# A change to a kernel

A Trainium2 kernel in raw Bass. Each change is traced through the code before it is run; then its result is given, and at the end why.

## The inputs

From the reference program:

~~~python
kernel_name = 'mk_gnn_resnorm_d2_gnn_r16_554ca6'
~~~

The reference program's inputs, by name, type and shape:

~~~text
x: float32 [6250, 256]
src: int32 [100000]
dst: int32 [100000]
edge_type_3: int32 [100000]
node_type_4: int32 [6250]
L0_gnn_W: float32 [256, 256]
L1_gnn_W_Q: float32 [3, 4, 8, 32, 32]
L1_gnn_W_K: float32 [3, 4, 8, 32, 32]
L1_gnn_W_V: float32 [3, 4, 8, 32, 32]
L1_gnn_W_E: float32 [3, 3, 8, 32, 32]
L1_gnn_mu: float32 [3, 8, 3]
L1_gnn_Wo: float32 [3, 256, 256]
L1_gnn_bo: float32 [3, 256]
L1_gnn_ln1_g: float32 [3, 256]
L1_gnn_ln1_b: float32 [3, 256]
L1_gnn_ln2_g: float32 [3, 256]
L1_gnn_ln2_b: float32 [3, 256]
L1_gnn_w1: float32 [3, 256, 1024]
L1_gnn_b1: float32 [3, 1024]
L1_gnn_w2: float32 [3, 1024, 256]
L1_gnn_b2: float32 [3, 256]
L1_gnn_out_g: float32 [256]
L1_gnn_out_b: float32 [256]
~~~

## The kernel

This version passes the check below. Parts that the changes do not touch are left out, as marked.

~~~python
import concourse.bass as bass
from concourse import mybir
from contextlib import ExitStack
F32 = mybir.dt.float32
I32 = mybir.dt.int32
BF16 = mybir.dt.bfloat16
U8 = mybir.dt.uint8
ALU = mybir.AluOpType
ACT = mybir.ActivationFunctionType
AX = mybir.AxisListType
PE_ENGINE = mybir.EngineType.PE
DVE_ENGINE = mybir.EngineType.DVE
ACT_ENGINE = mybir.EngineType.Activation
P = 128
N, E, D = 6250, 100000, 256
LAYERS, HEADS, HD = 3, 8, 32
NODE_TYPES, EDGE_TYPES = 4, 3
HIDDEN = 4 * D
WINDOWS = 50
# ... lines 20 to 23 left out
TILES = 16
DUOS = TILES // 2
NT = 832
BLOCKS = NT // TILES
PAIRS = NT // 2
RING = 16
# ... lines 30 to 33 left out
TURN_BANKS, IOTA_BANK = 2, 2
assert E // P + WINDOWS <= NT and N <= TYPE_STEP and NPAD < NOWHERE and NT % (2 * TILES) == 0 and TURNS % 2 == 0 and ROUNDS == TURNS
CHUNKS = -(-(NT + 1) // P)
# ... lines 37 to 42 left out
UROW = HEADS * UHEAD
# ... lines 44 to 48 left out
MARKS = CHUNKS * P // TILES
LOT = 8
LOT_DUOS = LOT // 2
# ... lines 52 to 60 left out
def need(eng, sem, value):
    if isinstance(value, int) and value <= 0:
        return
    eng.wait_ge(sem, value)
# ... lines 65 to 69 left out
def end_phase(nc, sems):
    engines = (nc.sync, nc.scalar, nc.vector, nc.tensor)
    for k, s in enumerate(sems):
# ... lines 73 to 85 left out
def reciprocal_sqrt(v, value, root, bits, half, done, count):
    at = [count]
    def then(inst):
        at[0] += 1
        inst.then_inc(done, 1)
        v.wait_ge(done, at[0])
# ... lines 92 to 99 left out
def constants(nc, g):
    with ExitStack() as ctx:
# ... lines 102 to 108 left out
        loaded = ctx.enter_context(nc.semaphore("const_loaded"))
        turned = ctx.enter_context(nc.semaphore("const_turned"))
        whole = N // P
        with nc.Block() as block:
# ... lines 113 to 120 left out
            def _(t):
                t.wait_ge(made, 6)
                t.wait_ge(masks, 3)
                t.transpose(g.ps[:, 0, 0:WINDOWS], type_rows_f[:], g.ident[0:WINDOWS, 0:WINDOWS]).then_inc(turned, 1)
            @block.gpsimd
            def _(pool):
                nc.gpsimd.memset(g.ident[:], 0.0).then_inc(made, 1)
# ... lines 128 to 131 left out
                nc.gpsimd.affine_select(out=g.tile_hot[:], in_=g.tile_hot[:], compare_op=ALU.is_ge, fill=0.0,
                                        base=0, pattern=[[-HEADS, TILES]], channel_multiplier=1).then_inc(made, 1)
# ... lines 134 to 138 left out
                nc.gpsimd.iota(diff[:], [[-1, P]], P, 1).then_inc(made, 1)
            @block.vector
            def _(v):
# ... lines 142 to 147 left out
                v.tensor_single_scalar(diff[:], diff[:], HEADS - 1, ALU.bitwise_and).then_inc(masks, 1)
                v.wait_ge(masks, 1)
                v.tensor_single_scalar(g.same_head[:], diff[:], 0, ALU.is_equal).then_inc(masks, 1)
                v.tensor_scalar(g.minus_ident[:], g.ident[:], -1.0, None, ALU.mult)
                v.tensor_copy(g.ident_b[:], g.ident[:])
# ... lines 153 to 157 left out
                for k in range(NODE_TYPES):
                    v.tensor_scalar(g.type_hot[:, :, k], type_col[:], float(k), None, ALU.is_equal)
        end_phase(nc, [made, masks, cleared, loaded, turned])
def index_tiles(nc, g):
    with ExitStack() as ctx:
        def sb(name, shape, dt=F32):
            return ctx.enter_context(nc.sbuf_tensor(name, shape, dt))
        def sem(name):
            s = ctx.enter_context(nc.semaphore(name))
            sems.append(s)
            return s
        sems = []
# ... lines 170 to 178 stand in the diff
        limit_col = sb("ix_limit_col", [P, 1])
        tile_iota = sb("ix_tile_iota", [P, CHUNKS])
        low = sb("ix_low", [P, CHUNKS, WINDOWS])
        first = sb("ix_first", [P, 1])
        probe = sb("ix_probe", [P, 1], I32)
        probed_rows = sb("ix_probed_rows", [P, P], I32)
# ... lines 185 to 187 left out
        end_col = sb("ix_end_col", [P, 1])
        end_diag = sb("ix_end_diag", [P, WINDOWS])
        work = sb("ix_work", [P, 12, WINDOWS])
        ints = sb("ix_ints", [P, WINDOWS], I32)
        mask = sb("ix_mask", [P, CHUNKS, WINDOWS])
# ... lines 193 to 199 stand in the diff
        listed = sb("ix_listed", [P, CHUNKS, 2 * P])
# ... lines 201 to 224 stand in the diff
        low_ready, low_counted, probe_ready, probed, end_ready, end_spread = (
            sem("ix_low_ready"), sem("ix_low_counted"), sem("ix_probe_ready"), g.probed, sem("ix_end_ready"),
            sem("ix_end_spread"))
        vec, base_ready, wdiag_ready, wrow_spread, wrow_copied = (
            sem("ix_vec"), sem("ix_base_ready"), sem("ix_wdiag_ready"), sem("ix_wrow_spread"), sem("ix_wrow_copied"))
# ... lines 230 to 244 stand in the diff
        tail = E // P - full * P
        rest = E % P
        with nc.Block() as block:
            @block.sync
            def _(sp):
                for a, src in enumerate((g.dst, g.src, g.edge_type)):
                    done = loaded if a == 0 else loaded_rest
                    sp.dma_start(raw[:, a, 0:full, :], src[0:full * P * P].rearrange("(c s e) -> s c e", c=full, s=P)).then_inc(done, 16)
                    if a == 0:
                        sp.wait_ge(cleared, 2)
                    sp.dma_start(raw[0:tail, a, full, :], src[full * P * P:E - rest].rearrange("(s e) -> s e", e=P)).then_inc(done, 16)
                    sp.dma_start(raw[tail:tail + 1, a, full, 0:rest], src[E - rest:E].rearrange("(s e) -> s e", s=1)).then_inc(done, 16)
                sp.wait_ge(loaded, 48)
                sp.dma_start(g.dst_d.rearrange("(c s) e -> s c e", s=P), raw[:, 0]).then_inc(rowed, 16)
                sp.wait_ge(packed, 1)
                sp.dma_start(g.pack_d[:, 0:P].rearrange("(c s) e -> s c e", s=P), pack[:]).then_inc(tabled, 16)
                sp.dma_start(g.pack_d[0:P - 1, P:2 * P], pack[1:P, 0, :]).then_inc(tabled, 16)
                sp.dma_start(g.pack_d[P - 1:(CHUNKS - 1) * P + P - 1, P:2 * P].rearrange("(c s) e -> s c e", s=P),
                             pack[:, 1:CHUNKS, :]).then_inc(tabled, 16)
# ... lines 264 to 275 left out
                sp.dma_start(g.key_d.rearrange("(c p) e -> p c e", p=P), key_row[:]).then_inc(stored, 16)
# ... lines 277 to 279 left out
            def _(pool):
                nc.gpsimd.iota(raw[:, 1, full, :], [[1, P]], 0, 0).then_inc(cleared, 1)
                nc.gpsimd.iota(limit_row[:], [[P, WINDOWS]], P, 0, allow_small_or_imprecise_dtypes=True)
                nc.gpsimd.iota(limit_col[:], [[0, 1]], P, P, allow_small_or_imprecise_dtypes=True)
                nc.gpsimd.iota(tile_iota[:], [[P, CHUNKS]], 0, 1, allow_small_or_imprecise_dtypes=True).then_inc(iotas, 1)
                pool.wait_ge(rowed, 16)
                pool.wait_ge(probe_ready, 1)
                nc.gpsimd.indirect_dma_start(probed_rows[:], None, g.dst_d, bass.IndirectOffsetOnAxis(probe[:], 0)).then_inc(probed, 16)
                pool.wait_ge(tabled, 48)
                pool.wait_ge(base_ready, 1)
# ... lines 290 to 296 stand in the diff
                    for j in range(2):
                        fetch_source(nc, g, n, j, g.idx_x[:, 2 * n + j:2 * n + j + 1])
            @block.tensor
            def _(t):
                t.wait_ge(low_ready, 1)
                for c in range(CHUNKS):
                    mm = t.matmul(ps[0:WINDOWS, 0, K_COL], low[:, c, :], g.ones[:, 0:1], start=c == 0, stop=c == CHUNKS - 1)
                mm.then_inc(low_counted, 1)
# ... lines 305 to 307 left out
                for c in range(CHUNKS):
                    mm = t.matmul(ps[:, 4 + c // 4, (c % 4) * P:(c % 4 + 1) * P], g.ones[:], wdiag[:, c, :], start=True, stop=True)
                mm.then_inc(wrow_spread, 1)
                for c in range(CHUNKS):
                    t.wait_ge(place_ready, c + 1)
# ... lines 313 to 341 stand in the diff
                    tr.then_inc(idx_turned, 1)
            @block.scalar
# ... lines 344 to 354 stand in the diff
                act.wait_ge(x_in, 16 * (-(-whole // (2 * CHUNK)) + 1))
                act.wait_ge(scales_ready, 1)
                for k in range(1, WINDOWS // CHUNK, 2):
                    for w in range(k * CHUNK, (k + 1) * CHUNK):
                        d = act.activation(x_rows[:, w, :], x_rows[:, w, :], ACT.Copy, scale=g.dis[:, w:w + 1])
                    d.then_inc(scaled_too, 1)
                act.wait_ge(idx_turned, 2)
                act.copy(g.idx_kv[:, 0:512], ps[:, 2, :])
                act.copy(g.idx_kv[:, 512:NT], ps[:, 3, 0:NT - 512])
            @block.vector
            def _(v):
                steps = [0]
                def then(inst):
                    steps[0] += 1
                    inst.then_inc(vec, 1)
                    v.wait_ge(vec, steps[0])
# ... lines 371 to 382 stand in the diff
                shape = [P, CHUNKS, WINDOWS]
                v.tensor_tensor(low[:], sample_f[:, :, None].to_broadcast(shape), limit_row[:, None, :].to_broadcast(shape),
                                ALU.is_lt).then_inc(low_ready, 1)
                v.tensor_single_scalar(low_bits[:], raw[:, 0], P - 1, ALU.bitwise_and)
                v.wait_ge(loaded_rest, 96)
                then(v.scalar_tensor_tensor(out=pack[:], in0=raw[:, 2], scalar=float(TYPE_STEP), in1=raw[:, 1], op0=ALU.mult, op1=ALU.add))
                v.scalar_tensor_tensor(out=pack[:], in0=pack[:], scalar=float(P), in1=low_bits[:], op0=ALU.mult, op1=ALU.add).then_inc(packed, 1)
# ... lines 390 to 396 left out
                then(v.scalar_tensor_tensor(out=end_col[:], in0=first[:], scalar=float(P), in1=count_col[:], op0=ALU.mult, op1=ALU.add))
                v.tensor_scalar(end_diag[:], g.ident[:, 0:WINDOWS], end_col[:], None, ALU.mult).then_inc(end_ready, 1)
# ... lines 399 to 421 left out
                v.tensor_single_scalar(base_row[:], base[:], 7, ALU.arith_shift_right).then_inc(base_ready, 1)
# ... lines 423 to 427 left out
                v.tensor_scalar(tv[:, WIN_P], tv[:, WIN], float(P), None, ALU.mult)
                then(v.tensor_scalar(tv[:, BEYOND], tile_iota[:], float(NT), None, ALU.is_ge))
                then(v.tensor_tensor(tv[:, WIN_NEXT], tv[:, WIN], tv[:, BEYOND], ALU.add))
                for c in range(CHUNKS):
                    d = v.tensor_scalar(wdiag[:, c, :], g.ident[:], tv[:, WIN_NEXT, c:c + 1], None, ALU.mult)
                d.then_inc(wdiag_ready, 1)
                for c in range(CHUNKS):
                    v.tensor_scalar(spare[:, c, :], g.iota[:], tv[:, LIVE, c:c + 1], float(4 * P), ALU.is_ge, ALU.mult)
                v.wait_ge(listed_in, 16 * CHUNKS)
                for k, shift in enumerate(SHIFTS):
                    width = P + shift - 1
                    then(v.copy_predicated(listed[:, :, 0:width], shift_bits[:, k, :, None].to_broadcast([P, CHUNKS, width]),
                                           listed[:, :, shift:shift + width]))
                then(v.tensor_copy(unpacked[:], listed[:, :, 0:P]))
                then(v.tensor_single_scalar(low_bits[:], unpacked[:], P - 1, ALU.bitwise_and))
                for c in range(CHUNKS):
                    v.tensor_tensor(place[:, c, :], low_bits[:, c, :], spare[:, c, :], ALU.add).then_inc(place_ready, 1)
# ... lines 445 to 476 stand in the diff
                then(v.tensor_scalar(work[:, SAFE], work[:, DEG], 1.0, None, ALU.max))
                reciprocal_sqrt(v, work[:, SAFE], work[:, ROOT], ints[:], work[:, HALF], vec, steps[0])
                steps[0] += RSQRT_SIGNALS
                v.scalar_tensor_tensor(out=g.dis[:], in0=work[:, DEG], scalar=0.0, in1=work[:, ROOT],
                                       op0=ALU.is_gt, op1=ALU.mult).then_inc(scales_ready, 1)
                v.wait_ge(scales_ready, 1)
                v.wait_ge(x_in, 16 * (-(-whole // (2 * CHUNK)) + 1))
                for k in range(0, WINDOWS // CHUNK, 2):
                    rows = x_rows[:, k * CHUNK:(k + 1) * CHUNK, :]
                    v.tensor_tensor(rows, rows, g.dis[:, k * CHUNK:(k + 1) * CHUNK, None].to_broadcast([P, CHUNK, D]),
                                    ALU.mult).then_inc(scaled, 1)
                then(v.tensor_tensor(spare[:], place[:], tv[:, WIN_P, :, None].to_broadcast([P, CHUNKS, P]), ALU.add))
                then(v.scalar_tensor_tensor(out=key_row[:], in0=spare[:], scalar=1.0, in1=valid[:], op0=ALU.add, op1=ALU.mult))
                v.tensor_scalar(key_row[:], key_row[:], -1.0, None, ALU.add).then_inc(key_row_ready, 1)
                v.memset(g.before[:, 0:1], 1.0)
                v.tensor_scalar(g.before[:, 1:BLOCKS], wrow[:, TILES - 1:NT - 1:TILES], -float(P), 1.0, ALU.mult, ALU.add)
                OWN, NEXT, LAST = range(3)
                def banks(of):
# ... lines 495 to 552 left out
                then(v.tensor_scalar(marks[:, START_W], marks[:, START_W], 1.0, None, ALU.add))
                then(v.scalar_tensor_tensor(out=marks[:, END_W], in0=marks[:, START_W], scalar=-float(ZERO_ROW),
                                            in1=marks[:, GOES_ON], op0=ALU.add, op1=ALU.mult))
                pairs = g.tab[0:1, 0:2 * BLOCKS].rearrange("p (b c) -> p b c", c=2)
                v.tensor_scalar(pairs[:, :, 0], marks[0:1, START_W, 0:BLOCKS], float(UROW), None, ALU.mult)
                v.tensor_scalar(pairs[:, :, 1], marks[0:1, END_W, 0:BLOCKS], float(ZERO_ROW), float(UROW), ALU.add, ALU.mult)
                first_bank = SUM_BANK * 512
                own, following, previous = bank_row[:, OWN], bank_row[:, NEXT], bank_row[:, LAST]
                banks(wrow[:])
# ... lines 562 to 565 left out
                then(v.memset(row_tmp[:], 0.0))
                banks(stretch)
                table(g.tab, LOTS, WORDS, 32, 0, 2 * LAG_Q, wrow, UROW, 2 * UROW)
                table(g.tab, LOTS, WORDS, 32, LOT, 2 * LAG_SUM, own, 512, first_bank)
                table(g.tab, LOTS, WORDS, 32, 2 * LOT, 2 * LAG_SUM, following, 512, first_bank)
# ... lines 571 to 577 stand in the diff
        bass.IndirectOffsetOnAxis(index, 0)).then_inc(g.landed[k], 16)
def gather_tiles(nc, pool, idx, used, fetch, first=0):
    for n in range(first, PAIRS):
        for sem in used:
            need_apart(pool, sem, n - RING + 1)
        for j in range(2):
            fetch(n % RING, j, idx[:, 2 * n + j:2 * n + j + 1])
GCN_EVAC = 3
BRING = 4
def gcn_edges(nc, g):
    with ExitStack() as ctx:
        def sb(name, shape, dt=F32):
            return ctx.enter_context(nc.sbuf_tensor(name, shape, dt))
        def sem(name):
            s = ctx.enter_context(nc.semaphore(name))
            sems.append(s)
            return s
        sems = []
        rows = g.gcn_rows
        hot = sb("gc_hot", [P, RING, 2, P])
# ... lines 598 to 619 left out
        with nc.Block() as block:
            @block.sync
            def _(sp):
                def load_keys(i):
                    for b in range(2):
                        tiles = g.key_d[bass.ds(2 * TILES * i + TILES * b, TILES), :]
                        sp.dma_start(kt[:, b, :], tiles[:, None, :].to_broadcast([TILES, HEADS, P])).then_inc(keys_in[b], 16)
# ... lines 627 to 634 left out
                def turn(i, last=False):
                    store_hots(i, 0)
                    need_apart(sp, rec_ready, i + 1)
                    sp.dma_start(g.rec_d[bass.ds(2 * i, 2)].rearrange("b p r -> p b r"), rec[:]).then_inc(stored, 16)
# ... lines 639 to 656 left out
            def _(act):
                def evacuate(n, j, words, w):
                    source, dest = flat[:, bass.ds(words[w], D)], g.sums[:, bass.ds(words[LOT + w], D)]
# ... lines 660 to 663 left out
                    act.copy(dest, source).then_inc(evacuated, 1)
                def turn(i, last=False):
                    for k in range(2 if last else RING):
# ... lines 667 to 672 left out
                        if not last:
# ... lines 674 to 678 left out
                            act.copy(hot_b[:, k % BRING], hot[:, k]).then_inc(hot_b_made, 1)
                            act.copy(hot8[:, b, u, :], hot[:, k].rearrange("p j n -> p (j n)")).then_inc(hot8_made, 1)
# ... lines 681 to 688 left out
            def _(t):
# ... lines 690 to 693 left out
                def turn(i):
                    for k in range(RING):
# ... lines 696 to 699 left out
                        at = [flat[:, bass.ds(words[2 * (k % LOT_DUOS) + j], D)] for j in range(2)]
# ... lines 701 to 705 left out
                        for j in range(2):
                            mm = t.matmul(g.ps[:, k % TURN_BANKS, j * P:(j + 1) * P], hot_b[:, k % BRING, j, :], g.ident_b[:],
                                          start=True, stop=True)
                        mm.then_inc(hot_b_turned, 1)
                        t.wait_ge(g.landed[k], 32 * i + 32)
                        for j in range(2):
                            mm = t.matmul(at[j], hot[:, k, j, :], rows[:, (2 * k + j) * D:(2 * k + j + 1) * D],
                                          start=False, stop=True, skip_group_check=True)
                            if j == 1:
                                mm.then_inc(summed, 1)
# ... lines 716 to 728 left out
            def _(v):
# ... lines 730 to 773 left out
                def make_hot(i, k):
                    n = RING * i + k
                    if k == 0:
                        need(v, hot_ready, n)
                        v.tensor_copy(place[:], g.minus_place[:, bass.ds(2 * RING * i, 2 * RING)]).then_inc(placed, 1)
# ... lines 779 to 781 left out
                    v.tensor_tensor(hot[:, k], minus_iota[:, None, :].to_broadcast([P, 2, P]),
                                    place[:, 2 * k:2 * k + 2, None].to_broadcast([P, 2, P]),
                                    ALU.is_equal).then_inc(hot_ready, 1)
                def copy_columns(i, k):
                    b, u = divmod(k, DUOS)
                    v.wait_ge(summed, RING * i + k + 1)
# ... lines 788 to 822 left out
def row_scales(v, s, rows, done, count):
# ... lines 824 to 827 left out
    of = slice(rows[0], rows[-1] + 1)
    v.wait_ge(done, count + 2)
    v.tensor_scalar(s.var[:, of], s.mom[:, of, 1], EPS, None, ALU.add).then_inc(done, 1)
# ... lines 831 to 885 left out
def gcn_nodes(nc, g):
    with ExitStack() as ctx:
        def sb(name, shape, dt=F32):
            return ctx.enter_context(nc.sbuf_tensor(name, shape, dt))
        def sem(name):
            s = ctx.enter_context(nc.semaphore(name))
            sems.append(s)
            return s
# ... lines 894 to 897 left out
        at = sb("gn_at", [P, 2, 2, 2, P])
# ... lines 899 to 901 left out
        scaled, turned, copied, mixed, added, vec, scales_ready, normed, normed_too, stored = (
            sem("gn_scaled"), sem("gn_turned"), sem("gn_copied"), sem("gn_mixed"), sem("gn_added"), sem("gn_vec"),
            sem("gn_scales_ready"), sem("gn_normed"), sem("gn_normed_too"), sem("gn_stored"))
        MIX_BANKS, PER_BATCH, LAG_NORM = 4, BATCH // 2, 7
        SHARED = STEPS - 3
        ps = g.ps
        pj = Projection(nc, g, 0, sb, sem, 6)
        pj.rows = lambda n, b: y[:, bass.ds(n, 1)].rearrange("p a c -> p (a c)")
        with nc.Block() as block:
            @block.sync
            def _(sp):
                sp.dma_start(w[:], g.gcn_w.rearrange("(c k) n -> k c n", c=2)).then_inc(w_in, 16)
                for k in range(BATCHES):
                    some = batch_of(k)
                    sp.dma_start(y[:, some[0]:some[-1] + 1], windows_in(g.x_d, some)).then_inc(x_in[k], 16)
                pj.load_weights(sp)
                for k in range(BATCHES):
                    some = batch_of(k)
# ... lines 920 to 922 left out
                    for dram in (g.x_d, g.x1_d):
                        sp.dma_start(windows_in(dram, some), y[:, some[0]:some[-1] + 1]).then_inc(stored, 16)
# ... lines 925 to 927 left out
            def _(t):
                def turn(n):
                    t.wait_ge(scaled, n + 1)
                    need(t, copied, n - 1)
                    for q in range(2 * windows_of(n)):
                        tr = t.transpose(ps[:, n % 2, q * P:(q + 1) * P], a[:, n % 2, q // 2, (q % 2) * P:(q % 2 + 1) * P],
                                         g.ident[:])
                    tr.then_inc(turned, 1)
                def mix(n):
                    t.wait_ge(copied, n + 1)
                    need(t, added, n - MIX_BANKS + 1)
                    for k in range(windows_of(n)):
                        for c in range(2):
                            mm = t.matmul(ps[:, 2 + n % MIX_BANKS, k * D:(k + 1) * D], at[:, n % 2, k, c, :], w[:, c, :],
                                          start=c == 0, stop=c == 1)
                    mm.then_inc(mixed, 1)
# ... lines 944 to 957 left out
            def _(act):
                def scale(n):
                    need(act, turned, n - 1)
                    for k, win in enumerate(step_of(n)):
                        d = act.activation(a[:, n % 2, k], g.sums[:, UROW * (win + 1):UROW * (win + 1) + D], ACT.Copy,
                                           scale=g.dis[:, win:win + 1])
                    d.then_inc(scaled, 1)
                def copy(n):
                    act.wait_ge(turned, n + 1)
                    need(act, mixed, n - 1)
                    width = 2 * windows_of(n) * P
                    act.copy(at[:, n % 2].rearrange("p w c n -> p (w c n)")[:, 0:width], ps[:, n % 2, 0:width]).then_inc(copied, 1)
                def normalize(n):
                    batch = n // PER_BATCH
                    act.wait_ge(scales_ready, batch + 1)
                    for win in step_of(n):
                        at_scale = win % BATCH
                        d = act.activation(y[:, win], y[:, win], ACT.Identity, bias=m.shift[:, batch % 2, at_scale:at_scale + 1],
                                           scale=m.rstd[:, batch % 2, at_scale:at_scale + 1])
# ... lines 977 to 1015 left out
            def _(v):
# ... lines 1017 to 1041 left out
                v.wait_ge(scales_ready, BATCHES)
# ... lines 1043 to 1051 left out
class Projection:
# ... lines 1053 to 1056 left out
        def sb(name, shape):
            return stage_sb(name + ("_next" if weight_bank == 3 else ""), shape)
# ... lines 1059 to 1077 left out
    def load_weights(self, sp):
        g, of = self.g, bass.ds(self.layer, 1)
        for t in range(NODE_TYPES):
            sp.dma_start(self.wk[t * HD:(t + 1) * HD, :, :], g.w_k[of, t].rearrange("a h d e -> (a d) h e")).then_inc(self.k_in, 16)
        sp.dma_start(self.we[:], g.w_e[of].rearrange("a t h m e -> (a m) t h e")).then_inc(self.k_in, 16)
        sp.dma_start(self.mu[:].rearrange("p h t -> p (h t)"),
                     g.mu[of].rearrange("a h t -> a (h t)").to_broadcast([P, HEADS * EDGE_TYPES])).then_inc(self.k_in, 16)
        for t in range(NODE_TYPES):
            rows = slice(t * HD, (t + 1) * HD)
            for dram, dest in ((g.w_q, self.w[rows, :, 0, :]), (g.w_v, self.w[rows, :, 1, :])):
                sp.dma_start(dest, dram[of, t].rearrange("a h d e -> (a d) h e")).then_inc(self.w_in, 16)
    def store_all(self, sp):
        g = self.g
        def store(i, both=True):
            for b in range(2 if both else 1):
                n = 2 * i + b
                sp.wait_ge(self.out_k, n + 1)
                rows = g.tab_d[:, bass.ds(P * n, P), :].rearrange("t p c -> p t c")
                sp.dma_start(rows[:, :, 0:D], self.ks[:, b].rearrange("p t h e -> p t (h e)")).then_inc(self.stored[b], 16)
# ... lines 1097 to 1105 left out
    def turn_weights(self, t):
        t.wait_ge(self.k_in, 16 * (NODE_TYPES + 2))
        for h in range(HEADS):
            tr = t.transpose(self.g.ps[0:HD, self.weight_bank + h // 4, (h % 4) * P:(h % 4 + 1) * P], self.wk[:, h, :], self.g.ident[:])
        tr.then_inc(self.kt_turned, 1)
    def mix_weights(self, t):
        t.wait_ge(self.kt_copied, 1)
        for h in range(HEADS):
            mm = t.matmul(self.g.ps[:, self.weight_bank + h // 4, (h % 4) * EDGE_TYPES * HD:(h % 4 + 1) * EDGE_TYPES * HD],
                          self.wkt[:, h, :], self.we[:, :, h, :], start=True, stop=True)
        mm.then_inc(self.w_mixed, 1)
    def turn(self, t, n, b):
        t.wait_ge(self.masked, n + 1)
        need(t, self.copied, n)
        for h in range(HEADS):
            tr = t.transpose(self.g.ps[:, h // 4, (h % 4) * P:(h % 4 + 1) * P],
                             self.xm[:, b, h].rearrange("p t d -> p (t d)"), self.g.ident[:])
        tr.then_inc(self.turned, 1)
    def mix(self, t, n, b):
# ... lines 1125 to 1127 left out
        for k, heads in enumerate(self.BANK_HEADS):
            for h in heads:
                mm = t.matmul(self.bank(b, k)[:, h - heads[0]], self.xmt[:, b, h, :], self.w[:, h], start=True, stop=True)
# ... lines 1131 to 1150 left out
    def copy(self, act, n, b):
        act.wait_ge(self.turned, n + 1)
        need(act, self.mixed, n - 1)
        act.copy(self.xmt[:, b].rearrange("p (k h) n -> p k (h n)", k=2), self.g.ps[:, 0:2, :]).then_inc(self.copied, 1)
# ... lines 1155 to 1205 left out
HRING = 4
WRING = 4
# ... lines 1208 to 1210 left out
class NodeWeights:
    def __init__(self, nc, ctx, tag):
        def sb(name, shape):
            return ctx.enter_context(nc.sbuf_tensor(name + tag, shape, F32))
# ... lines 1215 to 1218 left out
        self.rows = sb("nw_rows", [P, 6, D])
        self.loaded = ctx.enter_context(nc.semaphore("nw_loaded"))
def attention_edges(nc, g, layer, nw):
    with ExitStack() as ctx:
        def sb(name, shape, dt=F32):
            return ctx.enter_context(nc.sbuf_tensor(name + g.tag, shape, dt))
        def sem(name):
            s = ctx.enter_context(nc.semaphore(name))
            sems.append(s)
            return s
# ... lines 1229 to 1232 left out
        hot = sb("at_hot", [P, HRING, 2, P])
# ... lines 1234 to 1259 left out
        ps = g.ps
        flat = ps[:].rearrange("p b c -> p (b c)")
        SOFT_BANK, WEIGHT_BANK, Q_BANKS = 3, 2, 2
# ... lines 1263 to 1272 left out
        def steps(i, emit):
            for k in range(RING):
                def at(lag, k=k):
# ... lines 1276 to 1280 left out
        def soft_block(i, k, stage, back=1):
# ... lines 1282 to 1295 left out
        with nc.Block() as block:
# ... lines 1297 to 1340 left out
            def _(act):
                def evacuate(n, j, words, w, first_of_block=None):
                    source, dest = flat[:, bass.ds(words[w], UROW)], g.sums[:, bass.ds(words[LOT + w], UROW)]
# ... lines 1344 to 1391 left out
            def _(t):
# ... lines 1393 to 1396 left out
                def emit(k, at, i, words):
# ... lines 1398 to 1400 left out
                    if now := at(LAG_SUM):
# ... lines 1402 to 1408 left out
                        for j in range(2):
                            mm = t.matmul(own[j], hot[:, slot % HRING, j, :], wv[:, slot % WRING, j, :],
# ... lines 1411 to 1434 left out
                    if now := at(LAG_Q):
# ... lines 1436 to 1441 left out
                        for j in range(2):
                            mm = t.matmul(ps[:, slot % Q_BANKS, j * D:(j + 1) * D], hot_t[:, slot % HRING, j, :], q_rows[j],
# ... lines 1444 to 1570 left out
def attention_nodes(nc, g, layer, nw, following=None):
    with ExitStack() as ctx:
        def sb(name, shape, dt=F32):
            return ctx.enter_context(nc.sbuf_tensor(name + g.tag, shape, dt))
        def sem(name):
            s = ctx.enter_context(nc.semaphore(name))
            sems.append(s)
            return s
        sems = []
        wo, w1, w2, b1_row, rows, w_in = nw.wo, nw.w1, nw.w2, nw.b1_row, nw.rows, nw.loaded
# ... lines 1581 to 1583 left out
        some = sb("an_some", [P, 2, 2, HEADS])
        part = sb("an_part", [P, 2, 2, HEADS])
        a = sb("an_a", [P, 2, 2, D])
        at = sb("an_at", [P, 2, 2, P])
# ... lines 1588 to 1595 left out
        peeled, after = (4, 3) if last else (2, 2)
# ... lines 1597 to 1613 left out
        ps = g.ps
# ... lines 1615 to 1634 left out
        with nc.Block() as block:
# ... lines 1636 to 1672 left out
            def _(t):
# ... lines 1674 to 1676 left out
                def emit(n, b, i):
                    if real(n):
                        t.wait_ge(averaged, n + 1)
                        need(t, a_copied, n)
                        for q in range(2 * windows_of(n)):
                            tr = t.transpose(ps[:, 0, q * P:(q + 1) * P], a[:, b, q // 2, (q % 2) * P:(q % 2 + 1) * P], g.ident[:])
                        tr.then_inc(a_turned, 1)
                    if real(n - 2):
                        t.wait_ge(activated, HC * (n - 1) - 2)
                        need(t, vec2, CHAIN2 * (n - 3) + 1)
                        for w in range(windows_of(n - 2) if isinstance(n, int) else 2):
                            for c in range(HC):
                                if w == 0 and c == HC - 2:
                                    t.wait_ge(activated, HC * (n - 1))
                                mm = t.matmul(ps[:, 7, w * D:(w + 1) * D], ht[:, c, w * P:(w + 1) * P], w2[:, c, :],
                                              start=c == 0, stop=c == HC - 1)
                        mm.then_inc(fed, 1)
                    if real(n - 1):
# ... lines 1695 to 1697 left out
                        for c in range(2):
                            for w in range(wins):
                                q = 2 * c + w
                                tr = t.transpose(ps[:, 2, q * P:(q + 1) * P], x1[:, 1 - b, w, c * P:(c + 1) * P], g.ident[:])
                        tr.then_inc(x1_turned, 1)
                    if real(n):
                        t.wait_ge(a_copied, n + 1)
                        need(t, vec1, CHAIN1 * (n - 1) + 1)
                        for w in range(windows_of(n)):
                            for c in range(2):
                                mm = t.matmul(ps[:, 1, w * D:(w + 1) * D], at[:, w, c, :], wo[:, c, :], start=c == 0, stop=c == 1)
                        mm.then_inc(attended, 1)
                    if real(n - 1):
# ... lines 1711 to 1713 left out
                        for f in range(HC):
                            if f % 2 == 0:
                                need(t, activated, HC * (n - 2) + f + 2)
                            for c in range(2):
                                mm = t.matmul(ps[:, 3 + f // 2, (f % 2) * 2 * P:(f % 2 * 2 + wins) * P],
# ... lines 1719 to 1941 left out
        def sb(name, shape, dt=F32):
            return ctx.enter_context(nc.sbuf_tensor(name, shape, dt))
        g.ps = ctx.enter_context(nc.psum_tensor("ps", [P, 8, 512], F32))
        g.ident = sb("ident", [P, P])
        g.minus_ident = sb("minus_ident", [P, P])
        g.iota = sb("iota", [P, P])
# ... lines 1948 to 1961 left out
        with nc.sbuf_tensor("before", [P, BLOCKS], F32) as g.before, \
                nc.sbuf_tensor("minus_iota", [P, P], F32) as g.minus_iota, \
                nc.sbuf_tensor("minus_place", [P, CHUNKS * P], F32) as g.minus_place, \
# ... lines 1965 to 1996 left out
~~~

## The check

Each version is built for the chip and then run in the instruction-level simulator with its race detector on. The run must end, and the outputs must be finite and agree with the reference within bounds. A version can fail by a data race, a semaphore race, a deadlock, NaN or inf, wrong values, a read of memory that it has not written, or a refusal by the build. The simulator fills memory that was never written with NaN and refuses most reads of bytes that still belong to an earlier tile. The race detector takes semaphore waits and drains, with what follows from them, as order. Queue order serves between TensorE's matmuls and transposes, except in the row-tile case below; on another engine it does not order a compute instruction's write after an earlier compute instruction's read, whatever the distance. It also counts as data races, when nothing orders them, two engines on one PSUM bank and 32-partition quadrant, reads included; two matmuls from different row tiles of one tiling mode into one bank and quadrant; and two Pool instructions in which different Q7 cores both read or both write the same 16 partitions, the cores being counted from each operand's start partition. A wait on an engine's compute instruction covers its earlier compute instructions. Most reads of SBUF or PSUM bytes last written under another tensor's name are refused, padding included.

## Change 1, to the kernel above

~~~diff
--- before.py
+++ after.py
@@ -170,9 +170,13 @@
         lists = CHUNKS * P
         CHUNK = 5
         SHIFTS = (64, 32, 16, 8, 4, 2, 1)
-        HIST = 2 * TILES
+        HIGH, LOW = 32, 4
+        SETS = (range(0, 4), range(4, CHUNKS))
         raw = sb("ix_raw", [P, 3, CHUNKS, P], I32)
-        pack = sb("ix_pack", [P, CHUNKS, P])
+        MARK_WORDS = 9 * MARKS
+        room = sb("ix_room", [P, 7 * lists + MARK_WORDS])
+        pack, wdiag, kv_f, key_row = (room[:, k * lists:(k + 1) * lists].rearrange("p (c e) -> p c e", e=P) for k in range(4))
+        row_tmp = room[:, 4 * lists:5 * lists]
         low_bits = sb("ix_low_bits", [P, CHUNKS, P], I32)
         sample_f = sb("ix_sample_f", [P, CHUNKS])
         limit_row = sb("ix_limit_row", [P, WINDOWS])
@@ -193,7 +197,6 @@
         window_hot = sb("ix_window_hot", [P, CHUNKS, WINDOWS])
         tv = sb("ix_tile_values", [P, 8, CHUNKS])
         base = sb("ix_base", [P, CHUNKS], I32)
-        wdiag = sb("ix_wdiag", [P, CHUNKS, P])
         wrow = sb("ix_wrow", [P, CHUNKS * P])
         shift_bits = sb("ix_shift_bits", [P, len(SHIFTS), CHUNKS], I32)
         base_row = sb("ix_base_row", [P, CHUNKS], I32)
@@ -201,24 +204,22 @@
         unpacked = sb("ix_unpacked", [P, CHUNKS, P], I32)
         type_i = sb("ix_type_i", [P, CHUNKS, P], I32)
         src_f = sb("ix_src_f", [P, CHUNKS, P])
-        kv_f = sb("ix_kv_f", [P, CHUNKS, P])
         spare = sb("ix_spare", [P, CHUNKS, P])
         place = sb("ix_place", [P, CHUNKS, P])
         valid = sb("ix_valid", [P, CHUNKS, P])
-        key_row = sb("ix_key_row", [P, CHUNKS, P])
-        ones_b = sb("ix_ones_b", [P, 2], BF16)
-        hot = g.gcn_rows[:, 0:P * HIST].bitcast(BF16).rearrange("p (b n u) -> p b n u", b=2, n=P)
-        minus_nodes = g.gcn_rows[:, P * HIST:P * HIST * 3 // 2].bitcast(BF16).rearrange("p (n u) -> p n u", n=P)
-        minus_place_b = sb("ix_minus_place_b", [P, CHUNKS * P], BF16)
-        free = sb("ix_free", [P, 2 * CHUNKS * P + 9 * MARKS])
-        deg_cols = sb("ix_deg_cols", [P, CHUNKS * P])
-        deg_rows = g.gcn_rows[:, P * HIST * 3 // 2:P * HIST * 3 // 2 + CHUNKS * P]
+        part_b = sb("ix_part_b", [P, 2, lists], BF16)
+        place_i = raw[:].rearrange("p a c e -> p (a c e)")[:, 0:lists]
+        low_hot = raw[:].rearrange("p a c e -> p (a c e)")[:, lists:3 * lists].bitcast(BF16).rearrange("p (l t) -> p l t", l=LOW)
+        part_i = listed[:].rearrange("p c e -> p (c e)").bitcast(I32).rearrange("p (k t) -> p k t", k=2)
+        high_hots = (g.gcn_rows[:].bitcast(BF16).rearrange("p (h t) -> p h t", h=HIGH),
+                     room[:, 0:HIGH * 3 * P // 2].bitcast(BF16).rearrange("p (h t) -> p h t", h=HIGH))
+        counts = g.gcn_rows[:, 0:8 * P].rearrange("p (k l s) -> p k l s", k=2, l=LOW)
+        tile_degs = g.gcn_rows[:, 8 * P:16 * P].rearrange("p (k c h l) -> p k c h l", k=2, c=4, h=HIGH)
         row_int = low_bits[:].rearrange("p c e -> p (c e)")
         stretch, past = (listed[:].rearrange("p c e -> p (c e)")[:, k * lists:(k + 1) * lists] for k in range(2))
-        where = free[:, 0:2 * lists].rearrange("p (k t) -> p k t", k=2)
-        marks = free[:, 2 * lists:2 * lists + 9 * MARKS].rearrange("p (m b) -> p m b", m=9)
+        where = room[:, 5 * lists:7 * lists].rearrange("p (k t) -> p k t", k=2)
+        marks = room[:, 7 * lists:7 * lists + MARK_WORDS].rearrange("p (m b) -> p m b", m=9)
         bank_row = raw[:].rearrange("p a c e -> p a (c e)").bitcast(F32)
-        row_tmp = deg_cols
         cleared, iotas, loaded, loaded_rest, packed, tabled, rowed = (
             sem("ix_cleared"), sem("ix_iotas"), sem("ix_loaded"), sem("ix_loaded_rest"), sem("ix_packed"),
             sem("ix_tabled"), sem("ix_rowed"))
@@ -230,15 +231,29 @@
         listed_in, place_ready, place_turned, minus_ready, kv_ready, idx_turned = (
             g.listed_in, sem("ix_place_ready"), sem("ix_place_turned"), sem("ix_minus_ready"), sem("ix_kv_ready"),
             sem("ix_idx_turned"))
-        nodes_ready, hot_made, hot_used, degs_copied = (
-            sem("ix_nodes_ready"), sem("ix_hot_made"), sem("ix_hot_used"), sem("ix_degs_copied"))
-        deg_turned, deg_rows_ready, deg_ready, scales_ready = (
-            sem("ix_deg_turned"), sem("ix_deg_rows_ready"), sem("ix_deg_ready"), sem("ix_scales_ready"))
+        parted, low_made, high_made, counted, cut_out, cut_last = (
+            sem("ix_parted"), sem("ix_low_made"), sem("ix_high_made"), sem("ix_counted"), sem("ix_cut_out"),
+            sem("ix_cut_last"))
+        deg_turned, deg_rows_ready, deg_rows_last, deg_ready, scales_ready = (
+            sem("ix_deg_turned"), sem("ix_deg_rows_ready"), sem("ix_deg_rows_last"), sem("ix_deg_ready"),
+            sem("ix_scales_ready"))
         xs_stored, idx_x_ready = sem("ix_xs_stored"), sem("ix_idx_x_ready")
         x_in, scaled, scaled_too, key_row_ready, stored = (
             sem("ix_x_in"), sem("ix_scaled"), sem("ix_scaled_too"), sem("ix_key_row_ready"), sem("ix_stored"))
         ps = g.ps
         K_COL, END_AT, DEG_AT = slice(0, 1), slice(64, 64 + WINDOWS), slice(128, 128 + WINDOWS)
+        SET_BANK, TURN_BANK = (4, 0), (4, 5)
+        def tile_counts(k, tile):
+            at = SET_BANK[k] * 512 + tile * 4 * LOW
+            return ps[:].rearrange("p b c -> p (b c)")[0:len(SETS[k]) * HIGH, at:at + len(SETS[k]) * LOW]
+        def own_counts(k, c):
+            rows = slice(c * HIGH, (c + 1) * HIGH)
+            banks = ps[rows, SET_BANK[k]:SET_BANK[k] + 4, :].rearrange("p b (s u) -> p (b s) u", u=4 * LOW)
+            return (counts[rows, k].rearrange("p l s -> p s l"), banks[:, :, c * LOW:(c + 1) * LOW])
+        def turned_counts(k):
+            many = len(SETS[k])
+            source = ps[:, TURN_BANK[k], :].rearrange("p (l c h) -> p l c h", l=LOW, c=4)[:, :, 0:many, :]
+            return tile_degs[:, k, 0:many].rearrange("p c h l -> p l (c h)"), source.rearrange("p l c h -> p l (c h)")
         x_rows = g.sums[:, 0:WINDOWS * D].rearrange("p (w c) -> p w c", c=D)
         whole = N // P
         full = E // P // P
@@ -290,7 +305,6 @@
                 for c in range(CHUNKS):
                     nc.gpsimd.indirect_dma_start(listed[:, c, :], None, g.pack_d[0:E // P + 1, :],
                                                  bass.IndirectOffsetOnAxis(base_row[:, c:c + 1], 0)).then_inc(listed_in, 16)
-                pool.wait_ge(hot_used, NT // HIST)
                 pool.wait_ge(idx_x_ready, 1)
                 pool.wait_ge(xs_stored, 16 * (WINDOWS // CHUNK))
                 for n in range(AHEAD):
@@ -313,29 +327,34 @@
                     tr = t.transpose(ps[:, 2 + c // 4, (c % 4) * P:(c % 4 + 1) * P], place[:, c, :], g.ident[:])
                     if c in (3, CHUNKS - 1):
                         tr.then_inc(place_turned, 1)
-                def histogram(r, b):
-                    t.wait_ge(hot_made, r + 1)
-                    need(t, degs_copied, r - 1)
-                    for u in range(HIST):
-                        mm = t.matmul(ps[:, (1, 6)[b], u:u + 1], hot[:, b, :, u], ones_b[:, 0:1], start=True, stop=True)
-                    mm.then_inc(hot_used, 1)
-                histogram(0, 0)
-                histogram(1, 1)
-                with t.Fori(1, NT // HIST // 2) as i:
-                    histogram(2 * i, 0)
-                    histogram(2 * i + 1, 1)
-                t.wait_ge(degs_copied, NT // HIST)
+                t.wait_ge(minus_ready, 4)
+                t.wait_ge(parted, 2)
                 t.wait_ge(wrow_copied, 1)
+                t.wait_ge(low_made, 1)
+                for k, some in enumerate(SETS):
+                    t.wait_ge(high_made, k + 1)
+                    chunks = slice(some[0], some[-1] + 1)
+                    highs = high_hots[k].rearrange("p h (c s) -> p c h s", s=P)
+                    lows = low_hot.rearrange("p l (c s) -> p c l s", s=P)[:, chunks]
+                    for tile in range(P):
+                        mm = t.matmul(tile_counts(k, tile), highs[:, :, :, tile], lows[:, :, :, tile], start=True, stop=True)
+                    mm.then_inc(counted, 1)
+                for k, some in enumerate(SETS):
+                    t.wait_ge(cut_out, (4, 6)[k])
+                    if k == 1:
+                        t.wait_ge(cut_last, 1)
+                    rows = len(some) * HIGH
+                    for low_part in range(LOW):
+                        tr = t.transpose(ps[:, TURN_BANK[k], low_part * P:low_part * P + rows],
+                                         counts[0:rows, k, low_part, :], g.ident[0:rows, 0:rows])
+                    tr.then_inc(deg_turned, 1)
+                t.wait_ge(deg_rows_ready, 1)
+                t.wait_ge(deg_rows_last, 1)
                 for c in range(CHUNKS):
-                    tr = t.transpose(ps[:, 4 + c // 4, (c % 4) * P:(c % 4 + 1) * P], deg_cols[:, c * P:(c + 1) * P], g.ident[:])
-                tr.then_inc(deg_turned, 1)
-                t.wait_ge(deg_rows_ready, 1)
-                for c in range(CHUNKS):
-                    mm = t.matmul(ps[:, 0, DEG_AT], deg_rows[:, c * P:(c + 1) * P], window_hot[:, c, :],
+                    mm = t.matmul(ps[:, 0, DEG_AT], tile_degs[:, c // 4, c % 4].rearrange("p h l -> p (h l)"), window_hot[:, c, :],
                                   start=c == 0, stop=c == CHUNKS - 1)
                 mm.then_inc(deg_ready, 1)
                 t.wait_ge(kv_ready, 1)
-                t.wait_ge(minus_ready, 4)
                 for rows, bank in ((src_f, 6), (kv_f, 2)):
                     for c in range(CHUNKS):
                         tr = t.transpose(ps[:, bank + c // 4, (c % 4) * P:(c % 4 + 1) * P], rows[:, c, :], g.ident[:])
@@ -344,11 +363,15 @@
             def _(act):
                 for k, (start, stop) in enumerate(((0, 512), (512, lists))):
                     act.wait_ge(place_turned, k + 1)
-                    act.activation(minus_place_b[:, start:stop], ps[:, 2 + k, 0:stop - start], ACT.Copy, scale=-1.0).then_inc(minus_ready, 1)
-                    act.activation(g.minus_place[:, start:stop], ps[:, 2 + k, 0:stop - start], ACT.Copy, scale=-1.0).then_inc(minus_ready, 1)
+                    act.activation(g.minus_place[:, start:stop], ps[:, 2 + k, 0:stop - start], ACT.Copy, scale=-1.0).then_inc(minus_ready, 2)
+                act.wait_ge(counted, 1)
+                for c in range(4):
+                    act.copy(*own_counts(0, c)).then_inc(cut_out, 1)
+                act.wait_ge(counted, 2)
+                for c in range(2):
+                    act.copy(*own_counts(1, c)).then_inc(cut_out, 1)
                 act.wait_ge(deg_turned, 1)
-                act.copy(deg_rows[:, 0:512], ps[:, 4, :])
-                act.copy(deg_rows[:, 512:lists], ps[:, 5, 0:lists - 512]).then_inc(deg_rows_ready, 1)
+                act.copy(*turned_counts(0)).then_inc(deg_rows_ready, 1)
                 act.wait_ge(idx_turned, 1)
                 act.copy(g.idx_x[:, 0:512], ps[:, 6, :])
                 act.copy(g.idx_x[:, 512:NT], ps[:, 7, 0:NT - 512]).then_inc(idx_x_ready, 1)
@@ -371,12 +394,9 @@
                 v.memset(raw[:, 0, full, :], NOWHERE)
                 v.memset(raw[:, 2, full, :], 0).then_inc(cleared, 1)
                 v.memset(first[:], 0.0)
-                v.memset(ones_b[:], 1.0)
                 v.memset(g.tab[:], 0)
                 v.memset(g.gcn_tab[:], 0)
-                v.memset(deg_cols[:], 0.0)
                 v.tensor_scalar(g.minus_iota[:], g.iota[:], -1.0, None, ALU.mult)
-                v.tensor_scalar(minus_nodes, g.iota[:, :, None].to_broadcast([P, P, HIST]), -1.0, None, ALU.mult).then_inc(nodes_ready, 1)
                 v.wait_ge(iotas, 1)
                 v.wait_ge(loaded, 48)
                 then(v.tensor_copy(sample_f[:], raw[:, 0, :, 0]))
@@ -445,32 +465,34 @@
                 v.wait_ge(wrow_spread, 1)
                 v.tensor_copy(wrow[:], ps[:, 4:6, :].rearrange("p b c -> p (b c)")[:, 0:lists]).then_inc(wrow_copied, 1)
                 v.wait_ge(wrow_copied, 1)
-                def hots(r, b):
-                    need(v, hot_used, r - 1)
-                    tiles = minus_place_b[:, bass.ds(HIST * r, HIST)]
-                    v.tensor_tensor(hot[:, b], tiles[:, None, :].to_broadcast([P, P, HIST]), minus_nodes,
-                                    ALU.is_equal).then_inc(hot_made, 1)
-                def degs(r, b):
-                    v.wait_ge(hot_used, r + 1)
-                    v.tensor_copy(deg_cols[:, bass.ds(HIST * r, HIST)], ps[:, (1, 6)[b], 0:HIST]).then_inc(degs_copied, 1)
-                v.wait_ge(minus_ready, 4)
-                v.wait_ge(nodes_ready, 1)
-                hots(0, 0)
-                hots(1, 1)
-                degs(0, 0)
-                with v.Fori(1, NT // HIST // 2) as i:
-                    hots(2 * i, 0)
-                    degs(2 * i - 1, 1)
-                    hots(2 * i + 1, 1)
-                    degs(2 * i, 0)
-                degs(NT // HIST - 1, 1)
+                for k, (start, stop) in enumerate(((0, 512), (512, lists))):
+                    v.wait_ge(place_turned, k + 1)
+                    v.tensor_copy(place_i[:, start:stop], ps[:, 2 + k, 0:stop - start]).then_inc(parted, 1)
+                v.wait_ge(parted, 2)
+                v.tensor_single_scalar(part_i[:, 0], place_i, LOW - 1, ALU.bitwise_and).then_inc(parted, 1)
+                v.tensor_single_scalar(part_i[:, 1], place_i, LOW.bit_length() - 1, ALU.arith_shift_right).then_inc(parted, 1)
+                v.wait_ge(parted, 4)
+                v.tensor_copy(part_b[:], part_i).then_inc(parted, 1)
+                v.wait_ge(parted, 5)
+                for low_part in range(LOW):
+                    d = v.tensor_single_scalar(low_hot[:, low_part], part_b[:, 0], float(low_part), ALU.is_equal)
+                d.then_inc(low_made, 1)
+                for k, some in enumerate(SETS):
+                    of = slice(some[0] * P, (some[-1] + 1) * P)
+                    for high in range(HIGH):
+                        d = v.tensor_single_scalar(high_hots[k][:, high], part_b[:, 1, of], float(high), ALU.is_equal)
+                    d.then_inc(high_made, 1)
                 v.tensor_scalar(valid[:], place[:], float(P), None, ALU.is_lt)
                 then(v.tensor_single_scalar(unpacked[:], unpacked[:], 7, ALU.arith_shift_right))
                 v.tensor_single_scalar(type_i[:], unpacked[:], TYPE_STEP.bit_length() - 1, ALU.arith_shift_right)
                 then(v.tensor_single_scalar(low_bits[:], unpacked[:], TYPE_STEP - 1, ALU.bitwise_and))
                 then(v.tensor_copy(src_f[:], low_bits[:]))
+                v.wait_ge(counted, 2)
+                v.tensor_copy(*own_counts(1, 2)).then_inc(cut_last, 1)
                 v.scalar_tensor_tensor(out=kv_f[:], in0=type_i[:], scalar=float(FILLED * P), in1=src_f[:], op0=ALU.mult,
                                        op1=ALU.add).then_inc(kv_ready, 1)
+                v.wait_ge(deg_turned, 2)
+                v.tensor_copy(*turned_counts(1)).then_inc(deg_rows_last, 1)
                 DEG, SAFE, ROOT, HALF = 7, 8, 9, 10
                 v.wait_ge(deg_ready, 1)
                 then(v.tensor_copy(work[:, DEG], ps[:, 0, DEG_AT]))
@@ -571,7 +593,7 @@
                 table(g.tab, LOTS, WORDS, 64, 0, LAG_EVAC, previous, 512, first_bank)
                 table(g.tab, LOTS, WORDS, 64, LOT, LAG_EVAC, where[:, 0], UROW, UNREAD_ROW * UROW)
         end_phase(nc, sems)
-AHEAD = 10
+AHEAD = RING
 def fetch_source(nc, g, k, j, index):
     nc.gpsimd.indirect_dma_start(
         g.gcn_rows[:, (2 * k + j) * D:(2 * k + j + 1) * D], None, g.xs_d,
~~~

### Trace

1. The hunks, in order.
- Buffers: HIST goes; HIGH=32, LOW=4 and SETS (chunks 0–3 and 4–6) come. `room` holds pack, wdiag, kv_f, key_row, row_tmp, `where` and marks.
- Separate pack, wdiag, kv_f, key_row, ones_b, minus_place_b, free and deg_cols go.
- Semaphores: hot_made, hot_used, degs_copied and nodes_ready become parted, low_made, high_made, counted, cut_out, cut_last and deg_rows_last. View helpers name banks 4–7 and 0–3, then turn banks 4 and 5.
- Pool: the `hot_used` wait goes.
- Tensor: 128 matmuls per set, then transposes, then degree matmuls.
- Scalar: one negated copy per half of place, incrementing minus_ready by 2, then the cut copies.
- Vector setup: four fills go.
- Vector body: copies place from PSUM, splits it, and builds one-hots.
- AHEAD: 10 becomes RING.

2. Sizes. CHUNKS = ceil(833/128) = 7, lists = 896, MARKS = 56, MARK_WORDS = 504, so room has 6776 words. `high_hots[1]` takes 32*3*128/2 = 6144 words, which is 12288 bf16 = 32*384. `high_hots[0]` needs 32*512/2 = 8192 words; gcn_rows holds RING*2*D = 8192. low_hot takes words 896 to 2688 of raw, which has 3*7*128 = 2688. All fit.

3. SBUF space. Removed bytes: four lists of 3584, minus_place_b 1792, free 9184, deg_cols 3584, ones_b 4, together 28900. Added: 27104 + 3584 = 30688. Growth is under 2 KiB; the whole total cannot be formed from the printed lines.

4. Does `high_hots[1]` overwrite pack or wdiag while they are being read? The vector has passed `v.wait_ge(listed_in, 16 * CHUNKS)`, whose DMAs Pool issues after `pool.wait_ge(tabled, 48)`, so pack's stores have ended. `v.wait_ge(wrow_spread, 1)` ends the wdiag reads. Both close. kv_f is written again only after `v.wait_ge(counted, 2)`, so the second set's matmuls have read the room.

5. Does raw still have readers when place_i is written? The load of pack reads raw[:,1] and raw[:,2] under `then`, and dst's store is behind `pool.wait_ge(rowed, 16)`, hence behind listed_in. Those are closed by the same listed_in wait. part_i overwrites listed after `then(v.tensor_copy(unpacked[:], ...))`, which is complete.

6. Place copies, now in two engines. Tensor writes chunks 0–3 to bank 2 and 4–6 to bank 3, and increments place_turned after c=3 and c=6. Scalar, from the first line of its block:
`act.wait_ge(place_turned, k + 1)`
`act.activation(g.minus_place[:, start:stop], ps[:, 2 + k, 0:stop - start], ...)`.
Vector:
`v.wait_ge(place_turned, k + 1)`
`v.tensor_copy(place_i[:, start:stop], ps[:, 2 + k, 0:stop - start]).then_inc(parted, 1)`.
For k=0 both wait for place_turned 1 and both read bank 2, columns 0–511, all 128 partitions. For k=1 both wait for 2 and both read bank 3, columns 0–383.

7. Is there any order between those reads? Scalar's increments go to minus_ready. The old vector line `v.wait_ge(minus_ready, 4)` is removed, and the only waiter left is `t.wait_ge(minus_ready, 4)` on Tensor. Vector's increments go to parted; Scalar does not wait for parted. Vector's preceding waits are wrow_spread, signalled by Tensor before the place transposes, and wrow_copied, its own. Scalar's next wait is counted, after both activations. So no chain joins the Scalar read of bank 2 to the Vector read of bank 2, in either direction. The PSUM page of the Trainium skill states that ScalarE and VectorE reads of one bank and quadrant at the same time collide, read against read included, and the check counts it. All four quadrants of bank 2 are concerned, and then bank 3.

8. Could the engines be ordered by an earlier lag? Vector may reach its wait later because of the wrow copy, but that is timing, not a semaphore. Scalar has no event that Vector observes before this point. The pair stays unordered; this is a finding.

9. Values of the split. place is at most 127 + 512 = 639; high = 639>>2 = 159, exact in bf16, and an empty slot's high of 128 or more matches none of 0–31. Good.

10. Count matmuls. Tile 0 of set 0 writes bank 4, columns 0–15; tile 32 starts bank 5; tile 127 ends bank 7 at column 511. Set 1 writes 96 partitions, 12 columns, banks 0–3. Before them Tensor waits for wrow_copied (banks 4, 5), and parted 2 with minus_ready 4 (banks 2, 3). Each matmul has start=True on its own columns, so nothing accumulates across tiles.

11. Cuts. Scalar reads banks 4–7 after counted 1 while Tensor writes banks 0–3: distinct. For set 1, Scalar takes partitions 0–63 and Vector `own_counts(1, 2)` takes 64–95: distinct quadrants. Transposes of set 0 go to bank 4 after cut_out 4; set 1's go to bank 5 after cut_out 6 and cut_last 1, while Scalar may read bank 4. The degree matmuls into bank 0 come after both deg_rows waits, and bank 0 was cut by then.

12. gcn_rows reuse. counts is written after counted 1, so `high_hots[0]` has been read. The gathers with AHEAD = 16 fill every slot, but only after idx_x_ready, which follows idx_turned and so the degree matmuls on Tensor. The lost hot_used wait is thus covered. Semaphore counts agree: minus_ready 2+2=4, cut_out 4+2=6, parted 2 then 4 then 5.

13. Weighing. Everything but the place copies closes on printed lines. Steps 6–8 leave Scalar and Vector reading PSUM banks 2 and 3 with no order between them on any schedule, and this is met before any new count matmul. The forecast is a race report on a PSUM bank conflict.

Verdict before the run: it fails with a data race (chance of passing: 4 in 100).

### Result

The version was refused by the build.

~~~text
AssertionError: matmul: the stationary operand (lhsT) lowers to [[16384, 128], [128, 4], [512, 32]], which must be a [K, M] pattern with exactly one free dimension (got 3 dims including the partition dim); slice or rearrange lhsT so its free dims merge (the compiler back end: "RHS AP can only have one free dimension")
  line 2016, in kernel: gnn_kernel(nc, args, out)
  line 1990, in gnn_kernel: index_tiles(nc, g)
  line 313, in index_tiles: @block.tensor
  line 340, in _: mm = t.matmul(tile_counts(k, tile), highs[:, :, :, tile], lows[:, :, :, tile], start=True, stop=True)
~~~

## Trying a fix

The message refuses `highs[:, :, :, tile]` as `lhsT`: 4 chunks lie 128 elements apart and 32 highs lie 512 apart, under a partition step of 16384. The change stores each set as high, chunk, slot but multiplies as chunk, high, and 32 * 512 is not 128, so those two free dimensions cannot merge. Set 1, with high step 384, has the same slip. Storing chunk, high, slot gives high step 128 and chunk step 32 * 128 = 4096: one dimension of step 128. Swapping the product's order instead would scatter each chunk's rows over the quadrants that `own_counts` cuts. The writer must follow the new layout. Steps 6 to 8 found another fault, not reached by the build: Scalar and Vector read banks 2 and 3 unordered. Vector needs the removed wait on `minus_ready` before its copies.

~~~diff
--- before.py
+++ after.py
@@ -212,6 +212,6 @@
         low_hot = raw[:].rearrange("p a c e -> p (a c e)")[:, lists:3 * lists].bitcast(BF16).rearrange("p (l t) -> p l t", l=LOW)
         part_i = listed[:].rearrange("p c e -> p (c e)").bitcast(I32).rearrange("p (k t) -> p k t", k=2)
-        high_hots = (g.gcn_rows[:].bitcast(BF16).rearrange("p (h t) -> p h t", h=HIGH),
-                     room[:, 0:HIGH * 3 * P // 2].bitcast(BF16).rearrange("p (h t) -> p h t", h=HIGH))
+        high_hots = (g.gcn_rows[:].bitcast(BF16).rearrange("p (m s) -> p m s", s=P),
+                     room[:, 0:HIGH * 3 * P // 2].bitcast(BF16).rearrange("p (m s) -> p m s", s=P))
         counts = g.gcn_rows[:, 0:8 * P].rearrange("p (k l s) -> p k l s", k=2, l=LOW)
         tile_degs = g.gcn_rows[:, 8 * P:16 * P].rearrange("p (k c h l) -> p k c h l", k=2, c=4, h=HIGH)
@@ -335,8 +335,8 @@
                     t.wait_ge(high_made, k + 1)
                     chunks = slice(some[0], some[-1] + 1)
-                    highs = high_hots[k].rearrange("p h (c s) -> p c h s", s=P)
+                    highs = high_hots[k]
                     lows = low_hot.rearrange("p l (c s) -> p c l s", s=P)[:, chunks]
                     for tile in range(P):
-                        mm = t.matmul(tile_counts(k, tile), highs[:, :, :, tile], lows[:, :, :, tile], start=True, stop=True)
+                        mm = t.matmul(tile_counts(k, tile), highs[:, :, tile], lows[:, :, :, tile], start=True, stop=True)
                     mm.then_inc(counted, 1)
                 for k, some in enumerate(SETS):
@@ -466,6 +466,6 @@
                 v.tensor_copy(wrow[:], ps[:, 4:6, :].rearrange("p b c -> p (b c)")[:, 0:lists]).then_inc(wrow_copied, 1)
                 v.wait_ge(wrow_copied, 1)
+                v.wait_ge(minus_ready, 4)
                 for k, (start, stop) in enumerate(((0, 512), (512, lists))):
-                    v.wait_ge(place_turned, k + 1)
                     v.tensor_copy(place_i[:, start:stop], ps[:, 2 + k, 0:stop - start]).then_inc(parted, 1)
                 v.wait_ge(parted, 2)
@@ -480,6 +480,8 @@
                 for k, some in enumerate(SETS):
                     of = slice(some[0] * P, (some[-1] + 1) * P)
+                    high_out = high_hots[k].rearrange("p (c h) s -> p c h s", h=HIGH)
+                    high_in = part_b[:, 1, of].rearrange("p (c s) -> p c s", s=P)
                     for high in range(HIGH):
-                        d = v.tensor_single_scalar(high_hots[k][:, high], part_b[:, 1, of], float(high), ALU.is_equal)
+                        d = v.tensor_single_scalar(high_out[:, :, high], high_in, float(high), ALU.is_equal)
                     d.then_inc(high_made, 1)
                 v.tensor_scalar(valid[:], place[:], float(P), None, ALU.is_lt)
~~~

Both stationary operands become one run of step 128, with 128 and 96 columns, and the product keeps its chunk-by-high rows. The buffers keep 16384 and 12288 elements, so no space is added. The wait for `minus_ready` 4 puts both Scalar reads before the Vector reads and closes no cycle, since Scalar needs only `place_turned` there. The main risk is a further fault in later blocks that the refusal left unbuilt. Chance of passing: 77 in 100.

The patched version passed the check.

The run confirms that both stationary operands now build and that the result agrees within bounds; the version was not run on a chip. The wait on `minus_ready` was not tested alone, so the race it closes rests on the code. The text before the patch says that Vector "needs" that wait, but any order per bank would serve. The patch gives up one overlap: Vector's copy of bank 2 now waits for Scalar's read of bank 3 too.

## Why change 1 failed

The rule that decides the case is the message's: a stationary operand is a [K, M] pattern with exactly one free dimension. Two dimensions of more than one element each make one only when the outer step equals the inner step times the inner count. The old histogram kept to this: `hot[:, b, :, u]` leaves the node as its only free dimension.

The second fault, which the build did not reach, has the rule that step 7 takes from the skill: one bank and quadrant, two engines, reads included. Before the change only Scalar read the turned place from banks 2 and 3, while Vector took `minus_place_b` from SBUF after `v.wait_ge(minus_ready, 4)`.

On a chip. The build refuses this version, so no program exists and nothing reaches a chip.

The trace in hindsight. Step 10 is where the miss lies: "Tile 0 of set 0 writes bank 4, columns 0–15". It checked the output columns of the count matmuls, but never wrote down the pattern of `highs[:, :, :, tile]`, the stationary operand. Step 2 had the numbers for set 0, 32 highs in 8192 words, from which the steps follow. Step 13's "Everything but the place copies closes on printed lines" is therefore false, and its forecast is wrong: a build refusal comes before any race. A smaller slip is in step 1: three fills leave the vector setup, not four, namely those of `ones_b`, `deg_cols` and `minus_nodes`; it has no bearing on the result.

The race of steps 6–8 stands by the code and the skill's PSUM page, but no run showed it: the failing version was never simulated, and the patched version already orders the reads. So the trace found a second fault, not the one that stopped the build.

To carry over. When a change feeds a matmul a sliced, rearranged stationary operand, write its [step, count] list and check that the free dimensions merge into one: the outer step must equal the inner step times the inner count.
